# A change to a kernel

A Trainium2 kernel in raw Bass. Each change is traced through the code before it is run; then its result is given, and at the end why.

## The inputs

From the reference program:

~~~python
kernel_name = 'mk_metaformer_d2_conv_nchw256_r4_a414dd'
~~~

The reference program's inputs, by name, type and shape:

~~~text
x: float32 [8, 64, 16, 16]
L0_conv_w_off: float32 [27, 64, 3, 3]
L0_conv_b_off: float32 [27]
L0_conv_w: float32 [64, 64, 3, 3]
L0_conv_b: float32 [64]
L0_conv_gamma: float32 [64]
L0_conv_beta: float32 [64]
L0_conv_run_mean: float32 [64]
L0_conv_run_var: float32 [64]
L0_ffn_U_i: float32 [64, 64]
L0_ffn_V_i: float32 [64, 64]
L0_ffn_b_i: float32 [64]
L0_ffn_U_f: float32 [64, 64]
L0_ffn_V_f: float32 [64, 64]
L0_ffn_b_f: float32 [64]
L0_ffn_U_c: float32 [64, 64]
L0_ffn_V_c: float32 [64, 64]
L0_ffn_b_c: float32 [64]
L0_ffn_U_o: float32 [64, 64]
L0_ffn_V_o: float32 [64, 64]
L0_ffn_b_o: float32 [64]
L1_conv_offset_w: float32 [27, 64, 3, 3]
L1_conv_offset_b: float32 [27]
L1_conv_dcn_w: float32 [64, 64, 3, 3]
L1_ffn_router_w: float32 [8, 64]
L1_ffn_w1: float32 [8, 682, 64]
L1_ffn_w2: float32 [8, 64, 682]
L1_ffn_w3: float32 [8, 682, 64]
~~~

## The kernel

This version passes the check below.

~~~python
from contextlib import ExitStack
import concourse.bass as bass
from concourse import mybir
F32 = mybir.dt.float32
BF16 = mybir.dt.bfloat16
ALU = mybir.AluOpType
ACT = mybir.ActivationFunctionType
AX = mybir.AxisListType
B, C, H, W = 8, 64, 16, 16
T = H * W
BQ = B // 2
COLS = BQ * T
P = 2 * C
TAPS = 9
OFF = 3 * TAPS
PW = W + 2
PADN = PW * PW
NP = 6
KG = 3
MATS = 2 * TAPS * 2
TG = 4
NG = MATS // TG
LAG = 2
RING = 3
SLOTS = 2 * W
E = 8
HID = 682
HT = -(-HID // 128)
HP = HT * 128
NCH = 4
CH = B * T // NCH
JJ = CH // 128
def build(nc, x, consts, conv_w, conv_b, sample_w, bn, lstm_u, lstm_v, lstm_b, router, w13, w2, out):
    with ExitStack() as ctx:
        def sb(name, shape, dt=F32):
            return ctx.enter_context(nc.sbuf_tensor(name, shape, dt))
        def sem(name):
            return ctx.enter_context(nc.semaphore(name))
        bank = [ctx.enter_context(nc.psum_tensor(f"bank{i}", [P, 512], F32)) for i in range(8)]
        tent_c = sb("tent_c", [P, 2, 2, TAPS, 16])
        ident = sb("ident", [P, P])
        mean_w = sb("mean_w", [P, P])
        rank_c = sb("rank_c", [P, E])
        xs = sb("xs", [P, COLS])
        xn = sb("xn", [P, COLS + T])
        xc = sb("xc", [P, COLS])
        sq = sb("sq", [P, COLS])
        pad = [sb(f"pad{p}", [P, PADN]) for p in range(2)]
        convw = [sb(f"convw{l}", [P, 2, NP, OFF]) for l in range(2)]
        convb = sb("convb", [OFF, 2])
        samw = [sb(f"samw{l}", [P, 2, TAPS * C]) for l in range(2)]
        bnp = sb("bnp", [P, 6])
        bnw = sb("bnw", [P, 6])
        om = sb("om", [OFF, T])
        omt = [sb(f"omt{p}", [P, 2, OFF]) for p in range(2)]
        sig = [sb(f"sig{p}", [P, 2, TAPS]) for p in range(2)]
        dist = sb("dist", [P, 2, 2 * TAPS, 16])
        ndist = sb("ndist", [P, 2, 2 * TAPS, 16])
        tent = [sb(f"tent{p}", [P, 2, 2 * TAPS, 16]) for p in range(2)]
        tentx = [sb(f"tentx{p}", [P, 2, TAPS, 16]) for p in range(2)]
        st = [sb(f"st{p}", [P, 2, TAPS, 256]) for p in range(2)]
        smat = sb("smat", [P, RING, TG, 128])
        zw = [sb(f"zw{p}", [P, 2, TAPS * C]) for p in range(2)]
        osb = sb("osb", [P, 2, 2, C])
        ores = sb("ores", [P, T])
        lu = sb("lu", [P, 2, 192])
        lv = sb("lv", [C, 192])
        lb = sb("lb", [1, 192])
        ones = sb("ones", [1, 128])
        hr = sb("hr", [C, SLOTS, B])
        gate_i = sb("gate_i", [C, B, 2])
        cell = sb("cell", [C, B, 2])
        tcell = sb("tcell", [C, B])
        cand = sb("cand", [C, B, 2])
        og = sb("og", [C, B])
        hup = sb("hup", [P, 2, BQ, W])
        rw = sb("rw", [P, 2 * E])
        stage = sb("stage", [P, 2, 2 * HP])
        resid = sb("resid", [P, 2 * HP])
        wa = sb("wa", [P, E, 2 * HP], BF16)
        wb = sb("wb", [P, E, 2 * HP], BF16)
        wc = sb("wc", [P, E, 2 * HP], BF16)
        w2s = sb("w2s", [P, E, HT, C])
        def over(t, at, shape, dt=F32):
            n = 1
            for s in shape[1:]:
                n *= s
            flat = t.rearrange("p a b c -> p (a b c)")
            if dt == BF16:
                return flat[:, at:at + n // 2].bitcast(BF16)
            return flat[:, at:at + n]
        epsc = sb("epsc", [P, 2])
        st0, st1 = st[0][:, :, :, :], st[1][:, :, :, :]
        r12 = over(st0, 0, [P, 2 * COLS], BF16)
        r13 = over(st0, 1024, [P, 2 * COLS], BF16)
        x1 = over(st0, 2048, [P, COLS], BF16)
        x2 = over(st0, 2560, [P, COLS], BF16)
        x3 = over(st0, 3072, [P, COLS], BF16)
        acc = over(st1, 0, [P, 1024]).rearrange("p (j h c) -> p j h c", j=8, h=2)
        silu = over(st1, 1024, [P, 1024]).rearrange("p (u n) -> p u n", u=2)
        hid = over(st1, 2048, [P, 1536]).rearrange("p (u n) -> p u n", u=3)
        gt = over(st1, 3584, [P, 1024]).rearrange("p (k g e) -> p k g e", k=8, e=E)
        spare = smat[:, :, :, :].rearrange("p a b c -> p (a b c)")
        small = spare[:, 0:128].rearrange("p (k g) -> p k g", k=8)
        g1 = spare[:, 128:256].rearrange("p (j h e) -> p j h e", j=8, h=2)
        ge = spare[:, 256:272].rearrange("p (j h) -> p j h", j=8)
        S = {}
        def s(name):
            if name not in S:
                S[name] = sem(name)
            return S[name]
        for l in range(2):
            for n in ("pad_main", "pad_shift", "conv_done", "om_sb", "omt_ps", "omt_sb", "z_ps", "z_act",
                      "z_dve", "sig", "tent", "st_ready", "tr_done", "tr_copied", "sz_done",
                      "dist", "ndist", "tents", "osb", "out_ps", "out_sb", "res"):
                s(f"c{l}_{n}")
        for l in range(4):
            for n in ("mean", "xc", "sq", "var", "sd", "rs", "xn"):
                s(f"n{l}_{n}")
        for n in ("ld_const", "ld_x", "ld_conv", "ld_lstm", "ld_w2", "zero", "bn_a", "bn_d", "g_a", "g_b", "split_up", "tick", "tick_d", "g_c", "m_ge", "m_sm", "stage_in0", "stage_in1",
                  "split", "split_done", "l_x", "l_gi", "l_o", "l_act", "l_oact", "l_c", "l_tc", "l_h", "l_hc",
                  "l_up", "l_res", "l_init", "m_parts", "m_rep", "m_log", "m_max", "m_exp", "m_g", "m_acc0",
                  "m_h", "m_silu", "m_hid", "m_y", "m_acc", "m_tr", "m_out", "st_out"):
            s(n)
        def pixels(t, p0, p1, b4):
            return t[p0:p1, bass.ts(b4, T)]
        block = ctx.enter_context(nc.Block())
        @block.sync
        def _(sp):
            sp.dma_start(xs[0:C, :].rearrange("c (b t) -> c b t", b=BQ), x[0]).then_inc(s("ld_x"), 16)
            sp.dma_start(xs[C:P, :].rearrange("c (b t) -> c b t", b=BQ), x[1]).then_inc(s("ld_x"), 16)
            sp.dma_start(mean_w[:, :], consts[:, 0:P]).then_inc(s("ld_const"), 16)
            sp.dma_start(ident[:, :], consts[:, P:2 * P]).then_inc(s("ld_const"), 16)
            sp.dma_start(rank_c[:, :], consts[:, 2 * P:2 * P + E]).then_inc(s("ld_const"), 16)
            sp.dma_start(tent_c[:, :, :, :, :].rearrange("p a b c d -> p (a b c d)"),
                         consts[:, 2 * P + E:]).then_inc(s("ld_const"), 16)
            def load_expert(e, q):
                for hf in range(2):
                    sp.dma_start(stage[hf * C:hf * C + C, q, :], w13[e]).then_inc(s(f"stage_in{q}"), 16)
            load_expert(0, 0)
            load_expert(1, 1)
            with sp.Fori(1, E // 2) as i:
                for q in range(2):
                    sp.wait_ge(s("split"), 2 * i + q - 1)
                    load_expert(2 * i + q, q)
            for q in range(2):
                sp.wait_ge(s("m_out"), q + 1)
                for hf in range(2):
                    sp.dma_start(out[hf][:, 2 * q:2 * q + 2, :],
                                 xs[hf * C:hf * C + C, q * 512:q * 512 + 512]
                                 .rearrange("c (b t) -> c b t", b=2)).then_inc(s("st_out"), 16)
            sp.wait_ge(s("st_out"), 64)
        @block.tensor
        def _(pe):
            def norm(l, ready):
                for wait_sem, v in ready:
                    pe.wait_ge(s(wait_sem), v)
                for j in range(2):
                    nc.tensor.matmul(bank[j][:, :], mean_w[:, :], xs[:, j * 512:j * 512 + 512],
                                     start=True, stop=True).then_inc(s(f"n{l}_mean"), 1)
                for j in range(2):
                    pe.wait_ge(s(f"n{l}_sq"), j + 1)
                    nc.tensor.matmul(bank[2 + j][:, :], mean_w[:, :], sq[:, j * 512:j * 512 + 512],
                                     start=True, stop=True).then_inc(s(f"n{l}_var"), 1)
            def conv(l):
                c = f"c{l}_"
                pe.sem_inc(s(c + "tr_done"), 1 + NG)
                pe.sem_inc(s(c + "sz_done"), 1)
                pe.sem_inc(s(c + "out_ps"), 1)
                def offsets(m, p):
                    pe.wait_ge(s(c + "pad_main"), 2 * m + 2)
                    pe.wait_ge(s(c + "pad_shift"), m + 1)
                    pe.wait_ge(s(c + "omt_sb"), m)
                    img = pad[p][:, :].rearrange("p (y x) -> p y x", x=PW)
                    for j in range(NP):
                        ky, kx = j // 2, 2 * (j % 2)
                        mm = nc.tensor.matmul(bank[0][0:OFF, 0:T], convw[l][:, p, j, :],
                                              img[:, ky:ky + H, kx:kx + W], start=(j == 0), stop=(j == NP - 1))
                    mm.then_inc(s(c + "conv_done"), 1)
                    def taps(half):
                        pe.wait_ge(s(c + "z_act"), 2 * m + half)
                        pe.wait_ge(s(c + "z_dve"), 2 * m + half)
                        src = sq[:, p * T + half * 128:p * T + half * 128 + 128]
                        for j in range(2):
                            mm = nc.tensor.matmul(bank[1 + j][:, 0:288], src,
                                                  samw[l][:, p, j * 288:j * 288 + 288], start=True, stop=True)
                            mm.then_inc(s(c + "z_ps"), 1)
                    taps(0)
                    pe.wait_ge(s("ld_const"), 64)
                    pe.wait_ge(s(c + "om_sb"), m + 1)
                    for t in range(2):
                        mm = nc.tensor.transpose(bank[0][:, 256 + t * OFF:256 + (t + 1) * OFF],
                                                 om[:, t * 128:t * 128 + 128], ident[0:OFF, 0:OFF])
                    mm.then_inc(s(c + "omt_ps"), 1)
                    taps(1)
                def sample(m, p):
                    for g in range(NG + LAG):
                        if g < NG:
                            last = TG * g + TG - 1
                            pe.wait_ge(s(c + "st_ready"), 1 + 6 * m + last // (2 * KG) + 1)
                            if g >= RING:
                                pe.wait_ge(s(c + "tr_copied"), 1 + NG * m + g - RING + 1)
                            else:
                                pe.wait_ge(s(c + "tr_copied"), 1 + NG * m)
                            for k in range(TG):
                                t, tap, half = (TG * g + k) // 18, (TG * g + k) % 18 // 2, k % 2
                                mm = nc.tensor.transpose(bank[3 + g % RING][:, k * 128:k * 128 + 128],
                                                         st[p][:, t, tap, half * 128:half * 128 + 128], ident[:, :])
                            mm.then_inc(s(c + "tr_done"), 1)
                        if g >= LAG:
                            h = g - LAG
                            pe.wait_ge(s(c + "tr_copied"), 1 + NG * m + h + 1)
                            if h == 0:
                                pe.wait_ge(s(c + "z_act"), 2 * m + 2)
                                pe.wait_ge(s(c + "z_dve"), 2 * m + 2)
                            for k in range(TG):
                                a = TG * h + k
                                t, tap, half = a // 18, a % 18 // 2, k % 2
                                mm = nc.tensor.matmul(bank[6][:, (2 * p + t) * C:(2 * p + t + 1) * C],
                                                      smat[:, h % RING, k, :],
                                                      zw[p][:, half, tap * C:tap * C + C],
                                                      start=(p == 0 and a == 0), stop=(a % 18 == 17),
                                                      skip_group_check=True)
                            mm.then_inc(s(c + "sz_done"), 1)
                def turn(i):
                    pe.wait_ge(s(c + "osb"), i + 1)
                    pe.wait_ge(s(c + "out_sb"), 1 + i)
                    for t in range(2):
                        mm = nc.tensor.transpose(bank[7][:, t * 128:t * 128 + 128],
                                                 osb[:, t, :, :].rearrange("p h c -> p (h c)"), ident[:, :])
                    mm.then_inc(s(c + "out_ps"), 1)
                def pair(i, last):
                    offsets(2 * i + 1, 1)
                    sample(2 * i, 0)
                    if not last:
                        offsets(2 * i + 2, 0)
                    sample(2 * i + 1, 1)
                    turn(i)
                offsets(0, 0)
                with pe.Fori(0, BQ - 1) as i:
                    pair(i, False)
                pair(BQ - 1, True)
            pe.wait_ge(s("ld_const"), 64)
            norm(0, [("ld_x", 32)])
            pe.wait_ge(s("ld_conv"), 16 * 5)
            pe.wait_ge(s("n0_xn"), 2)
            conv(0)
            norm(1, [("c0_res", 1 + BQ)])
            pe.wait_ge(s("ld_lstm"), 16 * 3)
            pe.wait_ge(s("n1_xn"), 2)
            pe.wait_ge(s("l_init"), 4)
            def gates_x(r, q):
                for (bk, lo, m) in ((bank[q], 0, 128), (bank[2 + q], 128, C)):
                    nc.tensor.matmul(bk[0:m, 0:128], lb[:, lo:lo + m], ones[:, :],
                                     start=True, stop=False, skip_group_check=True)
                    for hf in range(2):
                        rhs = xn[:, bass.ds(r * W, COLS)].rearrange("p (b t) -> p b t", b=BQ)[:, :, 0:W]
                        nc.tensor.matmul(bk[0:m, hf * C:hf * C + C], lu[:, hf, lo:lo + m], rhs,
                                         start=False, stop=False, skip_group_check=True)
            gates_x(0, 0)
            with pe.Fori(0, H // 2) as i:
                for q in range(2):
                    for t in range(W):
                        slot = q * W + t
                        pe.wait_ge(s("l_h"), SLOTS * i + slot + 1)
                        prev = hr[:, (slot - 1) % SLOTS, :]
                        gi = bank[q][:, 0:128].rearrange("p (b t) -> p t b", t=W)[:, t, :]
                        go = bank[2 + q][0:C, 0:128].rearrange("p (b t) -> p t b", t=W)[:, t, :]
                        nc.tensor.matmul(gi, lv[:, 0:128], prev, start=False, stop=True,
                                         skip_group_check=True).then_inc(s("l_gi"), 1)
                        nc.tensor.matmul(go, lv[:, 128:192], prev, start=False, stop=True,
                                         skip_group_check=True).then_inc(s("l_o"), 1)
                        if t == 4:
                            gates_x(2 * i + q + 1, 1 - q)
            pe.wait_ge(s("ld_w2"), 48)
            norm(2, [("l_res", H + 2)])
            pe.wait_ge(s("n2_xn"), 2)
            conv(1)
            norm(3, [("c1_res", 1 + BQ)])
            pe.wait_ge(s("n3_xn"), 2)
            for j in range(8):
                mm = nc.tensor.matmul(bank[6][:, j * 16:j * 16 + 16], xn[:, j * 128:j * 128 + 128], rw[:, :],
                                      start=(j == 0), stop=True, skip_group_check=True)
            mm.then_inc(s("m_log"), 1)
            pe.wait_ge(s("m_rep"), 8)
            pe.wait_ge(s("split_done"), 1 + E)
            pe.wait_ge(s("split_up"), E)
            pe.wait_ge(s("ld_w2"), 48)
            U = NCH * HT
            with pe.Fori(0, E) as e:
                for u in range(U + 1):
                    if u < U:
                        ch, t = u // HT, u % HT
                        tok = slice(ch * CH, ch * CH + CH)
                        if u >= 2:
                            pe.wait_ge(s("m_hid"), 1 + U * e + u - 1)
                        else:
                            pe.wait_ge(s("m_hid"), 1 + U * e)
                        for k in range(2):
                            col = k * HP + t * 128
                            bk = bank[2 * k + u % 2]
                            nc.tensor.matmul(bk[:, :], wa[:, e, col:col + 128], r12[:, tok], start=True, stop=False)
                            nc.tensor.matmul(bk[:, :], wb[:, e, col:col + 128], r12[:, tok], start=False, stop=False)
                            mm = nc.tensor.matmul(bk[:, :], wc[:, e, col:col + 128], r13[:, tok],
                                                  start=False, stop=True)
                            mm.then_inc(s("m_h"), 1)
                    if u >= 1:
                        v = u - 1
                        ch, t = v // HT, v % HT
                        pe.wait_ge(s("m_hid"), 1 + U * e + v + 1)
                        if t == 0:
                            if ch >= 2:
                                pe.wait_ge(s("m_acc"), 1 + NCH * e + ch - 1)
                            else:
                                pe.wait_ge(s("m_acc"), 1 + NCH * e)
                        for j in range(JJ):
                            mm = nc.tensor.matmul(bank[4 + ch % 2][:, j * C:j * C + C],
                                                  hid[:, v % 3, j * 128:j * 128 + 128], w2s[:, e, t, :],
                                                  start=(t == 0 and j == 0), stop=(t == HT - 1),
                                                  skip_group_check=True)
                        if t == HT - 1:
                            mm.then_inc(s("m_y"), 1)
            pe.wait_ge(s("m_acc"), 1 + NCH * E)
            for j in range(8):
                mm = nc.tensor.transpose(bank[6 + j // 4][:, j % 4 * 128:j % 4 * 128 + 128],
                                         acc[:, j, :, :].rearrange("p h c -> p (h c)"), ident[:, :])
                if j % 4 == 3:
                    mm.then_inc(s("m_tr"), 1)
        @block.scalar
        def _(act):
            act.dma_start(convw[0][:, :, :, :], conv_w[0]).then_inc(s("ld_conv"), 16)
            act.dma_start(convb[:, :], conv_b).then_inc(s("ld_conv"), 16)
            act.dma_start(samw[0][:, :, :], sample_w[0]).then_inc(s("ld_conv"), 16)
            act.dma_start(bnp[:, :], bn).then_inc(s("ld_conv"), 16)
            act.dma_start(convw[1][:, :, :, :], conv_w[1]).then_inc(s("ld_conv"), 16)
            act.dma_start(samw[1][:, :, :], sample_w[1]).then_inc(s("ld_w2"), 16)
            act.dma_start(lu[:, :, :], lstm_u).then_inc(s("ld_lstm"), 16)
            act.dma_start(lv[:, :], lstm_v).then_inc(s("ld_lstm"), 16)
            act.dma_start(lb[:, :], lstm_b).then_inc(s("ld_lstm"), 16)
            act.dma_start(rw[:, :], router).then_inc(s("ld_w2"), 16)
            act.dma_start(w2s[:, :, :, :], w2).then_inc(s("ld_w2"), 16)
            def norm(l, eps):
                for j in range(2):
                    col = slice(j * 512, j * 512 + 512)
                    act.wait_ge(s(f"n{l}_xc"), j + 1)
                    nc.scalar.activation(sq[:, col], xc[:, col], ACT.Square).then_inc(s(f"n{l}_sq"), 1)
                for j in range(2):
                    col = slice(j * 512, j * 512 + 512)
                    act.wait_ge(s(f"n{l}_var"), j + 1)
                    nc.scalar.activation(sq[:, col], bank[2 + j][:, :], ACT.Sqrt,
                                         bias=epsc[:, eps:eps + 1]).then_inc(s(f"n{l}_sd"), 1)
            def conv(l):
                c = f"c{l}_"
                act.sem_inc(s(c + "tr_copied"), 1)
                act.sem_inc(s(c + "out_sb"), 1)
                def shift(m, p, b4):
                    if not (isinstance(m, int) and m == 0):
                        act.wait_ge(s(c + "z_ps"), 4 * (m - 1))
                    act.wait_ge(s(c + "pad_main"), 2 * m + 1)
                    dst = pad[p][C * (1 - p):C * (1 - p) + C, :].rearrange("c (y x) -> c y x", x=PW)
                    nc.scalar.copy(dst[:, 1:1 + H, 0:W],
                                   pixels(xn, C * p, C * p + C, b4).rearrange("c (y x) -> c y x", x=W))\
                        .then_inc(s(c + "pad_shift"), 1)
                def offsets(m, p, b4_next, more=True):
                    act.wait_ge(s(c + "conv_done"), m + 1)
                    nc.scalar.activation(om[:, :], bank[0][0:OFF, 0:T], ACT.Identity,
                                         bias=convb[:, l:l + 1]).then_inc(s(c + "om_sb"), 1)
                    act.wait_ge(s(c + "z_ps"), 4 * m + 1)
                    nc.scalar.copy(zw[p][:, 0, 0:288], bank[1][:, 0:288]).then_inc(s(c + "z_act"), 1)
                    if not (isinstance(m, int) and m == 0):
                        act.wait_ge(s(c + "tent"), 1 + m - 1)
                    act.wait_ge(s(c + "omt_ps"), m + 1)
                    nc.scalar.copy(omt[p][:, :, :].rearrange("p t k -> p (t k)"), bank[0][:, 256:256 + 2 * OFF])\
                        .then_inc(s(c + "omt_sb"), 1)
                    act.wait_ge(s(c + "z_ps"), 4 * m + 3)
                    nc.scalar.copy(zw[p][:, 1, 0:288], bank[1][:, 0:288]).then_inc(s(c + "z_act"), 1)
                    act.wait_ge(s(c + "omt_sb"), m + 1)
                    nc.scalar.activation(sig[p][:, :, :], omt[p][:, :, 2 * TAPS:OFF], ACT.Sigmoid)\
                        .then_inc(s(c + "sig"), 1)
                    if more:
                        shift(m + 1, 1 - p, b4_next)
                def copies(m, p):
                    for g in range(NG):
                        act.wait_ge(s(c + "tr_done"), 1 + NG * (m + 1) + g + 1)
                        act.wait_ge(s(c + "sz_done"), 1 + NG * m + max(g - RING + 1, 0))
                        nc.scalar.copy(smat[:, g % RING, :, :].rearrange("p k n -> p (k n)"),
                                       bank[3 + g % RING][:, :]).then_inc(s(c + "tr_copied"), 1)
                def result(i):
                    act.wait_ge(s(c + "sz_done"), 1 + NG * (2 * i + 2))
                    act.wait_ge(s(c + "out_ps"), 1 + i)
                    nc.scalar.copy(osb[:, :, :, :].rearrange("p t h c -> p h t c"),
                                   bank[6][:, 0:256].rearrange("p (h t c) -> p h t c", h=2, t=2))\
                        .then_inc(s(c + "osb"), 1)
                    act.wait_ge(s(c + "out_ps"), 1 + i + 1)
                    act.wait_ge(s(c + "res"), 1 + i)
                    if l == 0:
                        nc.scalar.activation(ores[:, :], bank[7][:, 0:T], ACT.Relu, scale=bnw[:, 2:3],
                                             bias=bnw[:, 4:5]).then_inc(s(c + "out_sb"), 1)
                    else:
                        nc.scalar.copy(ores[:, :], bank[7][:, 0:T]).then_inc(s(c + "out_sb"), 1)
                def pair(i, last):
                    offsets(2 * i + 1, 1, i + 1, not last)
                    copies(2 * i, 0)
                    if not last:
                        offsets(2 * i + 2, 0, i + 1)
                    copies(2 * i + 1, 1)
                    result(i)
                act.wait_ge(s(f"n{2 * l}_xn"), 2)
                act.wait_ge(s("zero"), 2)
                shift(0, 0, 0)
                offsets(0, 0, 0)
                with act.Fori(0, BQ - 1) as i:
                    pair(i, False)
                pair(BQ - 1, True)
            act.wait_ge(s("zero"), 4)
            norm(0, 0)
            act.wait_ge(s("ld_conv"), 16 * 5)
            nc.scalar.activation(bnw[:, 0:1], bnp[:, 3:4], ACT.Sqrt, bias=epsc[:, 1:2]).then_inc(s("bn_a"), 1)
            act.wait_ge(s("bn_d"), 5)
            conv(0)
            norm(1, 1)
            act.wait_ge(s("l_init"), 4)
            with act.Fori(0, H // 2) as i:
                for q in range(2):
                    for t in range(W):
                        slot = q * W + t
                        gates = bank[q][:, 0:128].rearrange("p (b t) -> p t b", t=W)[:, t, :]
                        gate_o = bank[2 + q][0:C, 0:128].rearrange("p (b t) -> p t b", t=W)[:, t, :]
                        act.wait_ge(s("l_gi"), SLOTS * i + slot + 1)
                        nc.scalar.activation(cand[:, :, 0], gates[0:C, :], ACT.Tanh).then_inc(s("l_act"), 1)
                        nc.scalar.activation(gate_i[:, :, 1],
                                             gates[C:P, :], ACT.Sigmoid).then_inc(s("l_act"), 1)
                        act.wait_ge(s("l_o"), SLOTS * i + slot + 1)
                        nc.scalar.activation(og[:, :], gate_o, ACT.Sigmoid).then_inc(s("l_oact"), 1)
                        act.wait_ge(s("l_c"), SLOTS * i + slot + 1)
                        nc.scalar.activation(tcell[:, :], cell[:, :, 1], ACT.Tanh).then_inc(s("l_tc"), 1)
                    act.wait_ge(s("l_h"), SLOTS * i + (q + 1) * W + 1)
                    for hf in range(2):
                        nc.scalar.copy(hup[C * hf:C * hf + C, q, :, :],
                                       hr[:, q * W:q * W + W, BQ * hf:BQ * hf + BQ].rearrange("p t b -> p b t"))\
                            .then_inc(s("l_up"), 1)
            norm(2, 0)
            conv(1)
            norm(3, 1)
            act.wait_ge(s("m_max"), 2)
            nc.scalar.activation(gt[:, 0, :, :], gt[:, 1, :, :], ACT.Exp).then_inc(s("m_exp"), 1)
            U = NCH * HT
            with act.Fori(0, E) as e:
                for u in range(U):
                    act.wait_ge(s("m_h"), 2 * U * e + 2 * u + 1)
                    nc.scalar.activation(silu[:, u % 2, :], bank[u % 2][:, :], ACT.Silu)\
                        .then_inc(s("m_silu"), 1)
        @block.gpsimd
        def _(gp):
            for p in range(2):
                nc.gpsimd.memset(pad[p][:, :], 0.0).then_inc(s("zero"), 1)
            nc.gpsimd.memset(epsc[:, 0:1], 1e-6).then_inc(s("zero"), 1)
            nc.gpsimd.memset(epsc[:, 1:2], 1e-5).then_inc(s("zero"), 1)
            def conv(l):
                c = f"c{l}_"
                def split(e, i, q):
                    gp.wait_ge(s(f"stage_in{q}"), 32 * (i + 1))
                    gp.sem_inc(s("tick"), 1)
                    nc.gpsimd.tensor_copy(wa[:, e, :], stage[:, q, :]).then_inc(s("g_a"), 1)
                    gp.wait_ge(s("g_a"), e + 1)
                    gp.wait_ge(s("split_done"), 1 + e)
                    gp.sem_inc(s("tick"), 1)
                    nc.gpsimd.tensor_tensor(resid[:, :], stage[:, q, :], wa[:, e, :], ALU.subtract)\
                        .then_inc(s("split"), 1)
                    gp.wait_ge(s("split"), e + 1)
                    nc.gpsimd.tensor_copy(wb[:, e, :], resid[:, :]).then_inc(s("g_b"), 1)
                    gp.wait_ge(s("g_b"), e + 1)
                    gp.sem_inc(s("tick"), 1)
                    nc.gpsimd.tensor_tensor(wc[0:C, e, :], resid[0:C, :], wb[0:C, e, :], ALU.subtract)\
                        .then_inc(s("split_done"), 1)
                def add(i):
                    gp.wait_ge(s(c + "out_sb"), 1 + i + 1)
                    gp.sem_inc(s("tick"), 1)
                    nc.gpsimd.tensor_tensor(pixels(xs, 0, P, i), pixels(xs, 0, P, i), ores[:, :], ALU.add)\
                        .then_inc(s(c + "res"), 1)
                def pair(i, last):
                    if l == 0:
                        split(2 * i, i, 0)
                        split(2 * i + 1, i, 1)
                    add(i)
                gp.sem_inc(s(c + "res"), 1)
                with gp.Fori(0, BQ - 1) as i:
                    pair(i, False)
                pair(BQ - 1, True)
            gp.sem_inc(s("split_done"), 1)
            conv(0)
            gp.sem_inc(s("l_res"), 2)
            xsv = xs[:, :].rearrange("p (b t) -> p b t", b=BQ)
            with gp.Fori(0, H // 2) as i:
                for q in range(2):
                    row = bass.ds((2 * i + q) * W, W)
                    gp.wait_ge(s("l_up"), 2 * (2 * i + q + 1))
                    gp.sem_inc(s("tick"), 1)
                    nc.gpsimd.tensor_tensor(xsv[:, :, row], xsv[:, :, row], hup[:, q, :, :], ALU.add)\
                        .then_inc(s("l_res"), 1)
            conv(1)
        @block.vector
        def _(dve):
            def norm(l):
                for j in range(2):
                    col = slice(j * 512, j * 512 + 512)
                    dve.wait_ge(s(f"n{l}_mean"), j + 1)
                    nc.vector.tensor_tensor(xc[:, col], xs[:, col], bank[j][:, :], ALU.subtract)\
                        .then_inc(s(f"n{l}_xc"), 1)
                for j in range(2):
                    col = slice(j * 512, j * 512 + 512)
                    dve.wait_ge(s(f"n{l}_sd"), j + 1)
                    nc.vector.reciprocal(sq[:, col], sq[:, col]).then_inc(s(f"n{l}_rs"), 1)
                    dve.wait_ge(s(f"n{l}_rs"), j + 1)
                    nc.vector.tensor_tensor(xn[:, col], xc[:, col], sq[:, col], ALU.mult)\
                        .then_inc(s(f"n{l}_xn"), 1)
            def conv(l):
                c = f"c{l}_"
                def offsets(m, p):
                    dve.wait_ge(s(c + "z_ps"), 4 * m + 2)
                    nc.vector.tensor_copy(zw[p][:, 0, 288:576], bank[2][:, 0:288]).then_inc(s(c + "z_dve"), 1)
                    dve.wait_ge(s(c + "omt_sb"), m + 1)
                    shift = omt[p][:, :, 0:2 * TAPS].unsqueeze(3).broadcast_to([P, 2, 2 * TAPS, 16])
                    nc.vector.tensor_tensor(dist[:, :, :, :], tent_c[:, :, :, :, :].rearrange("p t a k n -> p t (a k) n"),
                                            shift, ALU.add).then_inc(s(c + "dist"), 1)
                    dve.wait_ge(s(c + "dist"), m + 1)
                    nc.vector.scalar_tensor_tensor(out=ndist[:, :, :, :], in0=dist[:, :, :, :], scalar=-1.0,
                                                   in1=dist[:, :, :, :], op0=ALU.mult, op1=ALU.min)\
                        .then_inc(s(c + "ndist"), 1)
                    dve.wait_ge(s(c + "ndist"), m + 1)
                    dve.wait_ge(s(c + "st_ready"), 1 + 6 * m)
                    nc.vector.tensor_scalar(tent[p][:, :, :, :], ndist[:, :, :, :], 1.0, 0.0, ALU.add, ALU.max)\
                        .then_inc(s(c + "tents"), 1)
                    dve.wait_ge(s(c + "z_ps"), 4 * m + 4)
                    nc.vector.tensor_copy(zw[p][:, 1, 288:576], bank[2][:, 0:288]).then_inc(s(c + "z_dve"), 1)
                    dve.wait_ge(s(c + "tents"), m + 1)
                    dve.wait_ge(s(c + "sig"), m + 1)
                    nc.vector.tensor_tensor(tentx[p][:, :, :, :], tent[p][:, :, TAPS:2 * TAPS, :],
                                            sig[p][:, :, :].unsqueeze(3).broadcast_to([P, 2, TAPS, 16]), ALU.mult)\
                        .then_inc(s(c + "tent"), 1)
                def image(m, p, b4):
                    if not (isinstance(m, int) and m < 2):
                        dve.wait_ge(s(c + "z_ps"), 4 * (m - 1))
                        dve.sem_inc(s("tick_d"), 1)
                    nc.vector.tensor_copy(
                        pad[p][:, :].rearrange("c (y x) -> c y x", x=PW)[:, 1:1 + H, 1:1 + W],
                        pixels(xn, 0, P, b4).rearrange("c (y x) -> c y x", x=W)).then_inc(s(c + "pad_main"), 1)
                    nc.vector.tensor_copy(sq[:, p * T:p * T + T], pixels(xn, 0, P, b4))\
                        .then_inc(s(c + "pad_main"), 1)
                def outer(m, p):
                    dve.wait_ge(s(c + "tent"), 1 + m + 1)
                    dve.wait_ge(s(c + "tr_done"), 1 + NG * m)
                    for t in range(2):
                        for k in range(0, TAPS, KG):
                            ty = tent[p][:, t, k:k + KG, :].unsqueeze(3).broadcast_to([P, KG, 16, 16])
                            tx = tentx[p][:, t, k:k + KG, :].unsqueeze(2).broadcast_to([P, KG, 16, 16])
                            nc.vector.tensor_tensor(
                                st[p][:, t, k:k + KG, :].rearrange("p k (y x) -> p k y x", x=16), ty, tx, ALU.mult)\
                                .then_inc(s(c + "st_ready"), 1)
                def upper(e):
                    dve.wait_ge(s("g_a"), e + 1)
                    nc.vector.tensor_copy(wc[C:P, e, :], wa[C:P, e, :]).then_inc(s("split_up"), 1)
                dve.sem_inc(s(c + "tent"), 1)
                dve.sem_inc(s(c + "st_ready"), 1)
                dve.wait_ge(s(f"n{2 * l}_xn"), 2)
                dve.wait_ge(s("zero"), 2)
                image(0, 0, 0)
                image(1, 1, 0)
                def batch(m, p, b4_next):
                    offsets(m, p)
                    if b4_next is not None:
                        image(m + 2, p, b4_next)
                    outer(m, p)
                    if l == 0:
                        upper(m)
                with dve.Fori(0, BQ - 1) as i:
                    for p in range(2):
                        batch(2 * i + p, p, i + 1)
                for p in range(2):
                    batch(B - 2 + p, p, None)
            norm(0)
            dve.wait_ge(s("bn_a"), 1)
            nc.vector.reciprocal(bnw[:, 1:2], bnw[:, 0:1]).then_inc(s("bn_d"), 1)
            dve.wait_ge(s("bn_d"), 1)
            nc.vector.tensor_tensor(bnw[:, 2:3], bnw[:, 1:2], bnp[:, 0:1], ALU.mult).then_inc(s("bn_d"), 1)
            nc.vector.tensor_tensor(bnw[:, 3:4], bnp[:, 4:5], bnp[:, 2:3], ALU.subtract).then_inc(s("bn_d"), 1)
            dve.wait_ge(s("bn_d"), 3)
            nc.vector.tensor_tensor(bnw[:, 5:6], bnw[:, 3:4], bnw[:, 2:3], ALU.mult).then_inc(s("bn_d"), 1)
            dve.wait_ge(s("bn_d"), 4)
            nc.vector.tensor_tensor(bnw[:, 4:5], bnw[:, 5:6], bnp[:, 1:2], ALU.add).then_inc(s("bn_d"), 1)
            dve.wait_ge(s("ld_const"), 64)
            conv(0)
            norm(1)
            nc.vector.memset(hr[:, SLOTS - 1, :], 0.0).then_inc(s("l_init"), 1)
            nc.vector.memset(gate_i[:, :, :], 0.0).then_inc(s("l_init"), 1)
            nc.vector.memset(cell[:, :, :], 0.0).then_inc(s("l_init"), 1)
            nc.vector.memset(ones[:, :], 1.0).then_inc(s("l_init"), 1)
            nc.vector.memset(xn[:, COLS:COLS + T], 0.0).then_inc(s("l_h"), 1)
            dve.wait_ge(s("l_init"), 4)
            with dve.Fori(0, H // 2) as i:
                for q in range(2):
                    dve.wait_ge(s("l_res"), 1 + 2 * i + q)
                    for t in range(W):
                        slot = q * W + t
                        step = SLOTS * i + slot
                        dve.wait_ge(s("l_h"), step + 1)
                        nc.vector.tensor_tensor(cand[:, :, 1], hr[:, (slot - 1) % SLOTS, :],
                                                cell[:, :, 1], ALU.mult).then_inc(s("l_hc"), 1)
                        dve.wait_ge(s("l_act"), 2 * step + 2)
                        dve.wait_ge(s("l_hc"), step + 1)
                        nc.vector.tensor_tensor_scan(cell[:, :, :].rearrange("p b k -> p (b k)"),
                                                     gate_i[:, :, :].rearrange("p b k -> p (b k)"),
                                                     cand[:, :, :].rearrange("p b k -> p (b k)"), 0.0,
                                                     ALU.mult, ALU.add).then_inc(s("l_c"), 1)
                        dve.wait_ge(s("l_oact"), step + 1)
                        dve.wait_ge(s("l_tc"), step + 1)
                        nc.vector.tensor_tensor(hr[:, slot, :], og[:, :], tcell[:, :], ALU.mult)\
                            .then_inc(s("l_h"), 1)
            norm(2)
            conv(1)
            dve.sem_inc(s("m_hid"), 1)
            dve.sem_inc(s("m_acc"), 1)
            norm(3)
            dve.wait_ge(s("n3_xn"), 2)
            nc.vector.tensor_copy(x1, xn[:, 0:COLS]).then_inc(s("m_parts"), 1)
            dve.wait_ge(s("m_parts"), 1)
            nc.vector.tensor_tensor(xc[:, :], xn[:, 0:COLS], x1, ALU.subtract).then_inc(s("m_parts"), 1)
            dve.wait_ge(s("m_parts"), 2)
            nc.vector.tensor_copy(x2, xc[:, :]).then_inc(s("m_parts"), 1)
            dve.wait_ge(s("m_parts"), 3)
            nc.vector.tensor_tensor(x3, xc[:, :], x2, ALU.subtract).then_inc(s("m_parts"), 1)
            dve.wait_ge(s("m_parts"), 4)
            for hf in range(2):
                tok = slice(hf * COLS, hf * COLS + COLS)
                src = slice(hf * C, hf * C + C)
                for dst, lo, part in ((r12, 0, x1), (r12, C, x2), (r13, 0, x1), (r13, C, x3)):
                    nc.vector.tensor_copy(dst[lo:lo + C, tok], part[src, :]).then_inc(s("m_rep"), 1)
            def col(k):
                return gt[:, k, :, :]
            def wide(a):
                return a.unsqueeze(2).broadcast_to([P, 16, E])
            red = [small[:, k, :] for k in range(8)]
            sm = [0]
            def note(ins):
                sm[0] += 1
                ins.then_inc(s("m_sm"), 1)
                dve.wait_ge(s("m_sm"), sm[0])
            rank = rank_c[:, :].unsqueeze(1).broadcast_to([P, 16, E])
            dve.wait_ge(s("m_log"), 1)
            logits = bank[6][:, 0:128].rearrange("p (g e) -> p g e", e=E)
            nc.vector.reduce_max(red[0], logits, AX.X).then_inc(s("m_max"), 1)
            dve.wait_ge(s("m_max"), 1)
            nc.vector.tensor_tensor(col(1), logits, wide(red[0]), ALU.subtract).then_inc(s("m_max"), 1)
            dve.wait_ge(s("m_exp"), 1)
            note(nc.vector.reduce_sum(red[1], col(0), AX.X))
            note(nc.vector.reciprocal(red[2], red[1]))
            note(nc.vector.tensor_tensor(col(2), col(0), wide(red[2]), ALU.mult))
            note(nc.vector.reduce_max(red[3], col(2), AX.X))
            note(nc.vector.tensor_tensor(col(3), col(2), wide(red[3]), ALU.is_equal))
            note(nc.vector.tensor_tensor(col(4), col(3), rank, ALU.mult))
            note(nc.vector.reduce_max(red[4], col(4), AX.X))
            note(nc.vector.tensor_tensor(col(5), col(4), wide(red[4]), ALU.is_equal))
            note(nc.vector.scalar_tensor_tensor(out=col(6), in0=col(5), scalar=-2.0, in1=col(2),
                                                op0=ALU.mult, op1=ALU.add))
            note(nc.vector.reduce_max(red[5], col(6), AX.X))
            note(nc.vector.tensor_tensor(col(3), col(6), wide(red[5]), ALU.is_equal))
            note(nc.vector.tensor_tensor(col(4), col(3), rank, ALU.mult))
            note(nc.vector.reduce_max(red[4], col(4), AX.X))
            note(nc.vector.tensor_tensor(col(7), col(4), wide(red[4]), ALU.is_equal))
            note(nc.vector.scalar_tensor_tensor(out=red[6], in0=red[3], scalar=1e-9, in1=red[5],
                                                op0=ALU.add, op1=ALU.add))
            note(nc.vector.reciprocal(red[7], red[6]))
            note(nc.vector.tensor_tensor(col(5), col(5), wide(red[3]), ALU.mult))
            note(nc.vector.tensor_tensor(col(7), col(7), wide(red[5]), ALU.mult))
            note(nc.vector.tensor_tensor(col(5), col(5), col(7), ALU.add))
            note(nc.vector.tensor_tensor(g1[:, :, :, :].rearrange("p j h e -> p (j h) e"), col(5),
                                         wide(red[7]), ALU.mult))
            note(nc.vector.memset(acc, 0.0))
            U = NCH * HT
            with dve.Fori(0, E) as e:
                dve.wait_ge(s("m_acc"), 1 + NCH * e)
                nc.vector.tensor_copy(ge[:, :, :].unsqueeze(3), g1[:, :, :, bass.ds(e, 1)]).then_inc(s("m_ge"), 1)
                dve.wait_ge(s("m_ge"), e + 1)
                def gather(ch):
                    dve.wait_ge(s("m_y"), NCH * e + ch + 1)
                    dve.wait_ge(s("m_acc"), 1 + NCH * e + ch)
                    for jj in range(JJ):
                        j, hf = ch % 2 * JJ + jj, ch // 2
                        mm = nc.vector.scalar_tensor_tensor(
                            out=acc[:, j, hf, :], in0=bank[4 + ch % 2][:, jj * C:jj * C + C],
                            scalar=ge[:, j, hf:hf + 1], in1=acc[:, j, hf, :], op0=ALU.mult, op1=ALU.add)
                    mm.then_inc(s("m_acc"), 1)
                for u in range(U):
                    dve.wait_ge(s("m_silu"), U * e + u + 1)
                    dve.wait_ge(s("m_h"), 2 * U * e + 2 * u + 2)
                    nc.vector.tensor_tensor(hid[:, u % 3, :], silu[:, u % 2, :], bank[2 + u % 2][:, :],
                                            ALU.mult).then_inc(s("m_hid"), 1)
                    if u % HT == 0 and u > 0:
                        gather(u // HT - 1)
                gather(NCH - 1)
            for q in range(2):
                dve.wait_ge(s("m_tr"), q + 1)
                nc.vector.tensor_tensor(xs[:, q * 512:q * 512 + 512], xs[:, q * 512:q * 512 + 512],
                                        bank[6 + q][:, :], ALU.add).then_inc(s("m_out"), 1)
def kernel(**inputs):
    import numpy as np
    import concourse.bacc as bacc
    from concourse.bass_utils import run_bass_kernel_spmd
    a = {k: np.asarray(v) for k, v in inputs.items()}
    f = np.float32
    q = np.arange(P)
    pos = np.arange(16)
    tap = np.arange(TAPS)
    cy = 8 * np.arange(2)[None, :, None, None] + (q // W)[:, None, None, None] - 1 \
        + (tap // 3)[None, None, :, None] - pos
    cx = 0 * cy + (q % W)[:, None, None, None] - 1 + (tap % 3)[None, None, :, None] - pos
    tents = np.stack([cy, cx], 2).reshape(P, -1)
    mean = np.kron(np.eye(2), np.ones((C, C))) / C
    rank = np.tile(E - np.arange(E), (P, 1))
    consts = np.concatenate([mean, np.eye(P), rank, tents], 1).astype(f)
    def halves(t, fill):
        return np.stack([np.concatenate([t, fill], 0), np.concatenate([fill, t], 0)], 1)
    def conv_weights(w, order):
        w = w[order]
        main = np.stack([w[:, :, ky, kx] for ky in range(3) for kx in (0, 2)], 0)
        zero = np.zeros_like(w[:, :, 0, 0])
        side = np.stack([t for ky in range(3) for t in (w[:, :, ky, 1], zero)], 0)
        return halves(main.transpose(2, 0, 1), side.transpose(2, 0, 1))
    def sample_weights(w):
        t = w.transpose(1, 2, 3, 0).reshape(C, TAPS * C)
        return halves(t, np.zeros_like(t))
    split_yx = list(range(27))
    pairs_yx = list(range(0, 18, 2)) + list(range(1, 18, 2)) + list(range(18, 27))
    conv_w = np.stack([conv_weights(a["L0_conv_w_off"], split_yx), conv_weights(a["L1_conv_offset_w"], pairs_yx)])
    conv_b = np.stack([a["L0_conv_b_off"], a["L1_conv_offset_b"][pairs_yx]], 1)
    sample_w = np.stack([sample_weights(a["L0_conv_w"]), sample_weights(a["L1_conv_dcn_w"])])
    bn = np.stack([a["L0_conv_" + k] for k in ("gamma", "beta", "run_mean", "run_var", "b", "b")], 1)
    bn = np.concatenate([bn, bn], 0)
    gates = ("c", "i", "o")
    u = np.concatenate([a["L0_ffn_U_" + k] for k in gates], 1)
    lstm_u = halves(u, np.zeros_like(u))
    lstm_v = np.concatenate([a["L0_ffn_V_" + k] for k in gates], 1)
    lstm_b = np.concatenate([a["L0_ffn_b_" + k] for k in gates])[None]
    router = np.zeros((P, 2, E), f)
    router[:C, 0], router[C:, 1] = a["L1_ffn_router_w"].T, a["L1_ffn_router_w"].T
    w13 = np.zeros((E, C, 2, HP), f)
    w13[:, :, 0, :HID] = a["L1_ffn_w1"].transpose(0, 2, 1)
    w13[:, :, 1, :HID] = a["L1_ffn_w3"].transpose(0, 2, 1)
    w2 = np.zeros((E, HP, C), f)
    w2[:, :HID] = a["L1_ffn_w2"].transpose(0, 2, 1)
    w2 = w2.reshape(E, HT, 128, C).transpose(2, 0, 1, 3)
    arrays = dict(x=a["x"], consts=consts, conv_w=conv_w, conv_b=conv_b, sample_w=sample_w, bn=bn,
                  lstm_u=lstm_u, lstm_v=lstm_v, lstm_b=lstm_b, router=router.reshape(P, 2 * E),
                  w13=w13.reshape(E, C, 2 * HP), w2=w2)
    arrays = {k: np.ascontiguousarray(v) for k, v in arrays.items()}
    nc = bacc.Bacc("TRN2", target_bir_lowering=False, num_devices=1)
    dram = {k: nc.dram_tensor(k, v.shape, F32, kind="ExternalInput").ap() for k, v in arrays.items()}
    out = nc.dram_tensor("out", (B, C, H, W), F32, kind="ExternalOutput").ap()
    split = lambda t: t.rearrange("(h b) c y x -> h c b (y x)", h=2)
    build(nc, split(dram["x"]), *[dram[k] for k in list(arrays)[1:]], split(out))
    r = run_bass_kernel_spmd(nc, [arrays], core_ids=[0])
    return r.results[0]["out"]
~~~

## The check

Each version is built for the chip and then run in the instruction-level simulator with its race detector on. The run must end, and the outputs must be finite and agree with the reference within bounds. A version can fail by a data race, a semaphore race, a deadlock, NaN or inf, wrong values, a read of memory that it has not written, or a refusal by the build. The simulator fills memory that was never written with NaN and refuses most reads of bytes that still belong to an earlier tile.

## Change 1, to the kernel above

~~~diff
--- before.py
+++ after.py
@@ -249,15 +249,18 @@
             pe.wait_ge(s("ld_lstm"), 16 * 3)
             pe.wait_ge(s("n1_xn"), 2)
             pe.wait_ge(s("l_init"), 4)
-            def gates_x(r, q):
-                for (bk, lo, m) in ((bank[q], 0, 128), (bank[2 + q], 128, C)):
+            def gates_x(r, q, k):
+                bk, lo, m = ((bank[q], 0, 128), (bank[2 + q], 128, C))[k // 3]
+                if k % 3 == 0:
                     nc.tensor.matmul(bk[0:m, 0:128], lb[:, lo:lo + m], ones[:, :],
                                      start=True, stop=False, skip_group_check=True)
-                    for hf in range(2):
-                        rhs = xn[:, bass.ds(r * W, COLS)].rearrange("p (b t) -> p b t", b=BQ)[:, :, 0:W]
-                        nc.tensor.matmul(bk[0:m, hf * C:hf * C + C], lu[:, hf, lo:lo + m], rhs,
-                                         start=False, stop=False, skip_group_check=True)
-            gates_x(0, 0)
+                else:
+                    hf = k % 3 - 1
+                    rhs = xn[:, bass.ds(r * W, COLS)].rearrange("p (b t) -> p b t", b=BQ)[:, :, 0:W]
+                    nc.tensor.matmul(bk[0:m, hf * C:hf * C + C], lu[:, hf, lo:lo + m], rhs,
+                                     start=False, stop=False, skip_group_check=True)
+            for k in range(6):
+                gates_x(0, 0, k)
             with pe.Fori(0, H // 2) as i:
                 for q in range(2):
                     for t in range(W):
@@ -270,8 +273,8 @@
                                          skip_group_check=True).then_inc(s("l_gi"), 1)
                         nc.tensor.matmul(go, lv[:, 128:192], prev, start=False, stop=True,
                                          skip_group_check=True).then_inc(s("l_o"), 1)
-                        if t == 4:
-                            gates_x(2 * i + q + 1, 1 - q)
+                        if 4 <= t < 10:
+                            gates_x(2 * i + q + 1, 1 - q, t - 4)
             pe.wait_ge(s("ld_w2"), 48)
             norm(2, [("l_res", H + 2)])
             pe.wait_ge(s("n2_xn"), 2)
@@ -434,11 +437,6 @@
                         nc.scalar.activation(og[:, :], gate_o, ACT.Sigmoid).then_inc(s("l_oact"), 1)
                         act.wait_ge(s("l_c"), SLOTS * i + slot + 1)
                         nc.scalar.activation(tcell[:, :], cell[:, :, 1], ACT.Tanh).then_inc(s("l_tc"), 1)
-                    act.wait_ge(s("l_h"), SLOTS * i + (q + 1) * W + 1)
-                    for hf in range(2):
-                        nc.scalar.copy(hup[C * hf:C * hf + C, q, :, :],
-                                       hr[:, q * W:q * W + W, BQ * hf:BQ * hf + BQ].rearrange("p t b -> p b t"))\
-                            .then_inc(s("l_up"), 1)
             norm(2, 0)
             conv(1)
             norm(3, 1)
@@ -494,6 +492,12 @@
             with gp.Fori(0, H // 2) as i:
                 for q in range(2):
                     row = bass.ds((2 * i + q) * W, W)
+                    gp.wait_ge(s("l_h"), SLOTS * i + (q + 1) * W + 1)
+                    gp.sem_inc(s("tick"), 1)
+                    for hf in range(2):
+                        nc.gpsimd.tensor_copy(hup[C * hf:C * hf + C, q, :, :],
+                                              hr[:, q * W:q * W + W, BQ * hf:BQ * hf + BQ].rearrange("p t b -> p b t"))\
+                            .then_inc(s("l_up"), 1)
                     gp.wait_ge(s("l_up"), 2 * (2 * i + q + 1))
                     gp.sem_inc(s("tick"), 1)
                     nc.gpsimd.tensor_tensor(xsv[:, :, row], xsv[:, :, row], hup[:, q, :, :], ALU.add)\
~~~

### Trace

1. The diff, hunk by hunk.
- Hunk 1 (TensorE): `gates_x` gains an index `k` and issues one of its six matmuls per call; the prologue calls k = 0..5. Touches `bank[q]`, `bank[2 + q]`, `lb`, `ones`, `lu`, `xn`.
- Hunk 2 (TensorE): the next row's six matmuls into `bank[1 - q]` and `bank[3 - q]` are issued one per step at t = 4..9.
- Hunk 3 (ScalarE): the `l_h` wait and the two copies `hr` to `hup`, with their `l_up` increments, are removed.
- Hunk 4 (GpSimd): the same wait, a `tick` increment and two `tensor_copy` from `hr` to `hup`, each incrementing `l_up`, stand before the add into `xs`.

2. Hunk 1, indices. k = 0: `bank[q]`, lo 0, m 128, bias with `start=True`. k = 1, 2: hf = 0, 1, columns 0:64 and 64:128. k = 3: `bank[2 + q]`, lo 128, m 64, bias with `start=True`. k = 4, 5: `k % 3 - 1` gives hf = 0, 1. These are the old six matmuls in the old order, with unchanged operands.

3. Hunk 2, accumulation. Does a late `start=True` clear the bits of the open group? During row q the recurrent matmuls write `bank[q]` and `bank[2 + q]`; the starts at t = 4 and t = 7 land in `bank[1 - q]` and `bank[3 - q]`. The Trainium skill, PSUM — Partial Sum Buffer, says such a start clears only the bank holding its output, and that matmuls complete in program order. All six are issued by t = 9, ahead of the next row's t = 0. The sums are unchanged.

4. Hunk 2, readers of the banks being refilled. For row r = 1 (i = 0, q = 1), t = 4 has slot 20 and waits `l_h >= 21`. The counter holds 1 from the `xn` memset plus one per step, so step 19 has written `hr`. That write waited `l_oact` and `l_tc` at 20, and the scan before it waited `l_act >= 40`, so ScalarE's reads of `bank[0]` and `bank[2]` for steps 0..15 are complete. Calls at t = 5..9 wait on higher values. On the last trip r = 16 reads `xn` columns 256..1280, and 1024..1280 were set by the memset that gave `l_h` its first count. Closed by `pe.wait_ge(s("l_h"), SLOTS * i + slot + 1)`.

5. Hunk 3, what leaves with the block. ScalarE loses `l_h >= 16(r + 1) + 1` at the end of row r. Its next activations wait on `l_gi`, whose matmul waits the same `l_h` value on TensorE, so that order survives. After the last row ScalarE enters `norm(2, 0)`, gated by `n2_xc`, behind `l_res >= 18`. The copies also sat in ScalarE's queue behind earlier LSTM work, which steps 7 and 8 re-examine for the new engine.

6. Hunk 4, counts. Row r waits `l_h >= 16r + 17`: 17, 33, then 145 at r = 8, and 257 at r = 15, where the final count is 1 + 256. `l_up` reaches 2(r + 1) from the two copies, and the wait asks for exactly that, since later increments are issued behind it. `l_res` starts at 2 and ends at 18, which is `H + 2`. No cycle forms: VectorE's row r needs only adds of earlier rows, which need only earlier `l_h` counts.

7. Can VectorE overwrite `hr` slots before the copy has read them? The copies of row r read slots qW..qW+15; VectorE rewrites them in row r + 2, which opens with `dve.wait_ge(s("l_res"), 1 + 2 * i + q)`. For row r' that value is 1 + r', against a counter of 2 plus finished adds, so r' − 1 adds are done. Row 2 needs 3: add 0 is complete, and it waited `l_up >= 2`. Row 15 needs 16: adds 0..13 are complete. Rows 0 and 1 need 1 and 2 and write slots that no copy has yet read. Closed.

8. Can the copy overwrite `hup[:, q]` while the add of row r − 2 still reads it? GpSimd's stream is: wait `l_h`, copy, copy, wait `l_up`, add with `l_res`. No line on GpSimd waits on `l_res`, and the Trainium skill, GPSIMD Engine Reference, warns that consecutive instructions there are no barrier between cores, so queue position is not enough. The chain runs through VectorE. The copy of row 2 waits `l_h >= 49`, given by the last `hr` write of row 2, which VectorE issued after `l_res >= 3`, the completion of add 0. For row 15, `l_h >= 257` follows `l_res >= 16`, which covers add 13. Add r − 1 reads the other half, `hup[:, 1 - q]`. The hazard is ordered.

9. Copy to add. The add reads all 128 partitions of `hup[:, q]`, written by both copies, and `gp.wait_ge(s("l_up"), 2 * (2 * i + q + 1))` stands between them. The two copies write partitions 0..63 and 64..127, which are disjoint. The read of `hr` covers sixteen slots all written in that row before the `l_h` count, so no unwritten bytes are met.

10. The add into `xs` against `norm(1)`. GpSimd passes `l_h >= 17` only after VectorE ran row 0, which depends on TensorE's wait on `n1_xn`, downstream of every `norm(1)` read of `xs`. That order is kept.

11. Legality of the new copies. Both operands are fp32 in SBUF, so the PSUM ban on GpSimd is not met. Input shape is [64, 4, 16] after `p t b -> p b t`; output `hup[C * hf:C * hf + C, q]` is [64, 4, 16]. All offsets are static. For hf = 1 the input starts at partition 0 and the output at partition 64. The GPSIMD Engine Reference says each core serves its own sixteen partitions for ordinary compute, and that extended reach differs by core. Whether a `tensor_copy` between two start partitions is refused, the Trainium skill does not say. No other GpSimd instruction in this kernel shifts partitions, so the printed code does not settle it either. Both starts are quadrant boundaries and each operand takes 64 partitions from dim 0. This point stays open as a risk; no printed line shows a refusal.

12. Semaphore `tick`. It gains one increment per row and nothing waits on it. The new increment follows a wait directly, and the copies after it depend only on that wait.

13. Weighing. The matmul split keeps values, banks and order. Every count resolves. The riskiest new access for ordering is the copy into `hup[:, q]` over the add two rows back, closed by `dve.wait_ge(s("l_res"), 1 + 2 * i + q)` carried through `l_h`. The one unsettled point is the partition shift of the hf = 1 copy on GpSimd, which would show as a refusal at build if it is disallowed. No fault is certain from the printed lines, so a pass is expected.

Verdict before the run: it passes the check (chance of passing: 77 in 100).

### Result

The version failed with a data race.

~~~text
RaceCondition: Serialization hazard (Pool instruction with Q7 core 4 writing SBUF partitions 64-79 then Pool instruction with Q7 core 0 writing SBUF partitions 64-79): the earlier instruction is Pool instruction #50 and engine Pool is only synchronized with Pool instructions through #49 when the current instruction issues; two Q7 cores both reading, or both writing, the same 16 SBUF partitions at the same time can corrupt data and hang the Pool engine (seen on trn2 hardware). Make the Pool engine wait for the earlier instruction's completion before it issues the current one.
Earlier instruction:
I-3245 :  PL TensorTensor out=[dt.float32@xs_set:R[Pool_tmp_3250][[1024, 128], [256, 4], [1, 16]]] in=[dt.float32@xs_set:R[Pool_tmp_3250][[1024, 128], [256, 4], [1, 16]], dt.float32@hup_set:[[128, 128], [1, 64]]] op=AluOpType.add  update:S[l_res]++1
Current instruction:
I-3257 :  PL TensorCopy out=[dt.float32@hup_set+8256:[[128, 64], [1, 64]]] in=[dt.float32@hr_set+132:[[256, 64], [1, 4], [8, 16]]]  update:S[l_up]++1
~~~

## Trying a fix

The earlier line is an even row's `xs` add: its `hup` operand has no offset, so q = 0. Starting at partition 0, its core 4 writes partitions 64-79. The current line is the q = 1, hf = 1 copy: 8256 = 64 * 128 + 64. Its output starts at partition 64, so core 0 writes those partitions. Hunk 4's move of this copy to GpSimd set the fault off. Row r's `l_h` count carries only VectorE's `l_res >= 1 + r`, hence adds through r - 2; add r - 1 may still run. Step 8 compared only `hup` bytes. GpSimd must wait for the preceding add: `l_res` starts at 2, so r finished adds give 2 + r. Waiting before the copies covers both q and the trip boundary, and spares VectorE.

~~~diff
--- before.py
+++ after.py
@@ -494,4 +494,5 @@
                     row = bass.ds((2 * i + q) * W, W)
                     gp.wait_ge(s("l_h"), SLOTS * i + (q + 1) * W + 1)
+                    gp.wait_ge(s("l_res"), 2 * i + q + 2)
                     gp.sem_inc(s("tick"), 1)
                     for hf in range(2):
~~~

Row 0 asks for 2, which `sem_inc` supplies; row 15 asks for 17, reached after add 14. Every wait counts only earlier adds, so no cycle forms, and later `l_res` increments follow the wait. The two copies write disjoint halves and read `hr` through the same cores; the add waits for both. The last `conv(0)` add is ordered through `norm(1)` and `l_h`. A second hidden fault remains the main risk, though none is visible. Chance of passing: 90 in 100.

The patched version passed the check.

The run confirms that waiting for `l_res` at 2 + r clears the race and that the counts resolve; the patched version was not run on a chip. The patch cures the fault by completing add r − 1 first. It gives up the overlap of row r's copies with that add, for the hf = 0 copy too, which reads and writes partitions 0-63 through the add's own cores. No other printed place needs mending.

## Why change 1 failed

The deciding rule comes from the message: two Q7 cores must not both write, or both read, the same 16 partitions at once, even where the tensors differ, as `xs` and `hup` do here. In the original kernel the copy ran on ScalarE, and every operand of a GpSimd instruction started at partition 0, so each group of 16 kept one core. Chip harm rests on the message's "seen on trn2 hardware"; not run on a chip.

The trace in hindsight. Step 8 dismissed the pair that failed: "Add r − 1 reads the other half, `hup[:, 1 - q]`." It assumed that disjoint bytes make two GpSimd instructions safe, although it had noted that no GpSimd line waits on `l_res` and its VectorE chain reached only add r − 2.

Step 11 saw that "the input starts at partition 0 and the output at partition 64" but treated the shift only as a legality question. It never asked which core writes the upper partitions while the previous add, covering all 128, may still run. Its premise that each core serves its own fixed sixteen partitions is false here: the cores are counted from the operand's start partition. Joining steps 8 and 11 gave the pair from the printed lines; the rule that makes it a fault is in the message.

Step 12's "the copies after it depend only on that wait" falls with step 8, because the hf = 1 copy also needs the completion of the previous add. Step 13 ranked the add two rows back as the riskiest, where the add one row back was the open one, and it looked for the harm of the shift only in a refusal at build. The shifted copy builds in both the failing and the patched version, and its harm showed as a race. The counts in steps 4, 6, 7 and 8 hold on recount.

To carry over. When a copy whose input and output start at different partitions is moved onto GpSimd, work out which Q7 core reads and which core writes each group of 16 partitions. Check that every earlier GpSimd instruction reading or writing those partitions in the same way from another core, in any tensor, has its completion waited on first.
